# A change to a kernel

A Trainium2 kernel in Tile. Each change is traced through the code before it is run; then its result is given, and at the end why.

## The inputs

From the reference program:

~~~python
kernel_name = 'mk_adaln_d1_jaxref_r4_85f897'
~~~

The reference program's inputs, by name, type and shape:

~~~text
L0_attn_x: float32 [1, 2048, 1024]
L0_attn_Wq: float32 [1024, 1024]
L0_attn_Wk: float32 [1024, 256]
L0_attn_Wv: float32 [1024, 256]
L0_attn_Wo: float32 [1024, 1024]
L0_ffn_route_w: float32 [8, 1024]
L0_ffn_A: float32 [8, 16, 1024]
L0_ffn_Bw: float32 [8, 1024, 16]
L0_c: float32 [1, 1024]
L0_wmod: float32 [1024, 6144]
~~~

## The kernel

This version passes the check below. Parts that the changes do not touch are left out, as marked.

~~~python
import collections
import math
from contextlib import ExitStack
import concourse.bass as bass
import concourse.tile as tile
from concourse import mybir
from concourse.masks import make_identity
from concourse._compat import with_exitstack
F32 = mybir.dt.float32
BF16 = mybir.dt.bfloat16
AF = mybir.ActivationFunctionType
ALU = mybir.AluOpType
AX = mybir.AxisListType
PSUM = bass.MemoryType.PSUM
P = 128
T = 2048
D = 1024
NC = D // P
HD = 32
NG = 8
E, R = 8, 16
ER = E * R
QB = 512
NQB = T // QB
TB = 256
EPS = 1e-5
MASKED = -3.0e38
ROPE_BASE = 500000.0
NW = 5
# ... lines 30 to 39 stand in the diff
    "root": (0.0, "", (("act", 0.45),)),
    "step": (0.0, "", (("dve", 0.6),)),
    "apply": (0.0, "", (("act", 1.2),)),
    "mark": (0.0, "", ()),
    "flip": (0.45, "W", FLIP),
    "route": (0.95, "C", (("dve", 1.3),)),
    "flip_wh": (0.12, "W", (("act", 0.4),)),
# ... lines 47 to 49 left out
TAIL = (
    NORM + ("flip", "flip") + NORM + ("route", "flip", "flip", "flip_wh", "route", "low", "low_out")
    + ("flip_wh", "low", "low_out")
)
PRE = tuple(k for k in NORM for _ in range(2)) + ("mark",)
TO_ENGINE, TO_PE, BETWEEN = 0.25, 0.2, 0.15
class Plan:
    FIELDS = (
# ... lines 58 to 64 stand in the diff
ENGINE = {"dve": Plan.DVE, "act": Plan.ACT, "pool": Plan.POOL}
# ... lines 66 to 72 stand in the diff
    marks = [i for i, k in enumerate(trail) if k == "mark"] or [-1]
    used, freed = 0, 0
    at = []
    seen_marks = 0
    token = gates["taken"]
    tokens_for = {}
    if trail[: len(PRE)] == list(PRE):
        token += 2
        tokens_for[0] = token
    for p in parts:
# ... lines 83 to 85 left out
        if p.mark:
            wait = marks[seen_marks] + 1
            seen_marks += 1
        need.append(wait)
        at.append((used, freed, token))
        freed += p.frees
        if p.push[-len(PRE) :] == PRE or p.push[: len(PRE)] == PRE:
            token += 2
            tokens_for[len(trail) + (0 if p.push[: len(PRE)] == PRE else len(p.push) - len(PRE))] = token
        for k in p.push:
# ... lines 96 to 102 stand in the diff
        if form == "R":
            price = 0.225 if old != "R" else 0.03
        elif form == "C":
            price = 0.14 if old == "R" else 0.16 if old == "W" else 0.03
        else:
            price = 0.22 if old == "R" else 0.16 if old == "C" else 0.06
        s[FORM] = form
        at = s[PE] + price
        return ready if ready > at else at
    def use(s, engine, us, after):
# ... lines 113 to 123 left out
    def divide(s):
        s[LATER] -= 1
        if s[LATER]:
            done = use(s, DVE, 0.83, s[RD] + BETWEEN)
        else:
            s[DIVIDED] = use(s, POOL, 1.27, s[DVE] + 0.09 + BETWEEN)
        s[PATH] = ("V", s[PATH])
    def maxima(s):
        n, t, kc = ahead[s[MAXIMA]]
# ... lines 133 to 139 stand in the diff
            if kc == qb and not on_pe:
# ... lines 141 to 147 stand in the diff
        n = s[ROWS]
        s[PE] = start(s, "C", max(s[T0], s[MINUS][n])) + 0.3
        s[WORK] += 0.3
        done = use(s, ACT, 0.5, s[PE] + TO_ENGINE)
        read(s, done)
        s[MINUS] = s[MINUS][:n] + (done + TO_PE,) + s[MINUS][n + 1 :]
        s[ROWS] += 1
    def scores(s):
        n, kc = tiles[s[SCORED]]
        if kc == 0:
            s[NOW] = n
            flush(s)
        width = QB - max(0, kc * P - steps[n][0] * QB)
        s[PE] = start(s, "R", max(s[T0], s[T1], s[MINUS][n] - 0.00167 * width)) + 0.00209 * width
        s[WORK] += 0.00209 * width
        if kc >= 4 * steps[n][0]:
            s[PE] += 0.13
        free, s[ETS] = s[ETS][0], s[ETS][1:]
        after = max(s[PE] + TO_ENGINE, free)
        for pr in range(2):
# ... lines 168 to 174 stand in the diff
    def sums(s):
        i = s[SUMMED]
        n, kc = tiles[i]
        nk = 4 * (steps[n][0] + 1)
        width = QB - max(0, kc * P - steps[n][0] * QB)
        ready = et_ready(s, i)
        s[PE] = start(s, "C", max(ready + TO_PE, s[SUM_BANK] if kc == 0 else 0.0)) + 0.00167 * width
        s[WORK] += 0.00167 * width
        if kc == nk - 1:
            s[SUM_BANK] = use(s, ACT, 0.5, s[PE] + TO_ENGINE) + TO_PE
        adder, us = (DVE, 0.0043) if n == last_step else (POOL, 0.00875)
# ... lines 186 to 192 left out
    def shares(s):
        flush(s)
        n = s[SHARED]
        ready = max(s[T0], s[ACC] + TO_PE, et_ready(s, ends[n] - 1) + TO_PE)
        s[PE] = start(s, "C", ready) + 0.00167 * (QB + 384)
        s[WORK] += 0.00167 * (QB + 384)
        s[ACC_FREE] = s[PE] + TO_ENGINE
        free_et(s, s[PE], 2)
        s[RD] = use(s, ACT, 0.5, s[PE] + TO_ENGINE)
        read(s, s[RD])
        s[LATER] = 5
        s[SHARED] += 1
    def other(s):
# ... lines 206 to 212 stand in the diff
            ready = max(ready, s[PART] + TO_PE)
        if p.divided:
            ready = max(ready, s[DIVIDED] + TO_PE)
        s[PE] = start(s, p.form, ready) + p.cost
        s[WORK] += p.cost
        s[CREDIT] -= p.cost
        for _ in range(p.frees):
            s[QUEUE] = max(s[QUEUE], s[PE] + 0.3) + 1.5
# ... lines 221 to 227 stand in the diff
        s[FILL] += 1
    def evict(s, who):
        done, after = 0.0, s[PE] + TO_ENGINE
        for e, us in who:
            if e == "pool":
                use(s, POOL, us, done + BETWEEN)
            else:
                done = max(done, use(s, ENGINE[e], us, after))
        return done
# ... lines 237 to 243 stand in the diff
            s[BANK] = done + TO_PE
            s[PART] = max(s[PART], done)
            if trail[s[TRAIL]] == "low_out":
                s[TOKENS] += 1
        else:
            for e, took in who:
                s[PART] = use(s, ENGINE[e], took, s[PART] + BETWEEN)
        s[TRAIL] += 1
        s[PATH] = ("T", s[PATH])
    def choices(s):
        found = []
        free2 = max(s[T0], s[T1])
# ... lines 256 to 265 stand in the diff
            n, kc = tiles[s[SCORED]]
            if n < s[ROWS] and s[SCORED] - s[SUMMED] < 2 and not (s[SHARED] < n and kc > 1):
# ... lines 268 to 279 stand in the diff
            found.append((max(s[BANK], s[PART] + TO_PE), "T", follow))
        i = s[FILL]
        if i < len(parts):
            p = parts[i]
            if (
                p.when <= s[NOW] and need[i] <= s[TRAIL] and at[i][2] <= s[TOKENS]
                and len(s[COME]) >= at[i][0]
                and (s[CREDIT] > -3.0 or behind or s[OPEN])
# ... lines 288 to 293 stand in the diff
        due.append(starts[n + 1] + span * (kc + LEAD) / (4 * (steps[n][0] + 1)))
    due.append(len(ahead))
    s = [0.0] * len(Plan.FIELDS)
    s[FORM], s[OPEN] = "C", False
    for f in (MAXIMA, SCORED, SUMMED, ROWS, SHARED, FILL, TRAIL, LATER):
        s[f] = 0
    s[KNOWN] = known
# ... lines 301 to 307 stand in the diff
    WIDTH, GRAIN = 120, 0.4
    PACE_OTHER, PACE_MAXIMA = 0.3, 1.0
    waiting = {0: [s]}
    key = 0
    top = 0
    best = None
    while key <= top:
        states = waiting.pop(key, ())
        key += 1
# ... lines 317 to 319 left out
        for s in states:
# ... lines 321 to 324 left out
            mark = (s[MAXIMA], s[SCORED], s[SUMMED], s[ROWS], s[SHARED], s[FILL], s[TRAIL], s[FORM])
            if mark not in kept or lost < kept[mark][0]:
                kept[mark] = (lost, s)
        for _, s in sorted(kept.values(), key=lambda k: k[0])[:WIDTH]:
# ... lines 329 to 342 left out
            if not found:
                if s[TRAIL] < s[KNOWN] and not KINDS[trail[s[TRAIL]]][0]:
# ... lines 345 to 347 left out
                    waiting.setdefault(k if k >= key else key, []).append(s)
# ... lines 349 to 352 left out
            for ready, letter, act in found:
# ... lines 354 to 362 left out
                waiting.setdefault(k, []).append(new)
                if k > top:
                    top = k
    order = []
    path = best[PATH]
    while path:
        order.append(path[0])
        path = path[1]
# ... lines 371 to 388 left out
):
    nc = tc.nc
    ctx.enter_context(tc.manual_schedule())
    const = ctx.enter_context(tc.tile_pool(name="const", bufs=1))
    wpool = ctx.enter_context(tc.tile_pool(name="wpool", bufs=NW))
    xpool = ctx.enter_context(tc.tile_pool(name="xpool", bufs=NX))
    qpool = ctx.enter_context(tc.tile_pool(name="qpool", bufs=12))
    one = ctx.enter_context(tc.tile_pool(name="one", bufs=1))
    two = ctx.enter_context(tc.tile_pool(name="two", bufs=2))
    tiny = ctx.enter_context(tc.tile_pool(name="tiny", bufs=4))
    epool = ctx.enter_context(tc.tile_pool(name="epool", bufs=4))
    ps_s = ctx.enter_context(tc.tile_pool(name="ps_s", bufs=3, space=PSUM))
    ps_o = ctx.enter_context(tc.tile_pool(name="ps_o", bufs=1, space=PSUM))
# ... lines 402 to 421 left out
    nc.gpsimd.affine_select(
        out=causal, in_=causal, pattern=[[0, 1], [-1, P]], compare_op=ALU.is_ge,
        fill=MASKED, base=0, channel_multiplier=1,
# ... lines 425 to 436 left out
    for j in range(4):
        rows = slice(j * HD, (j + 1) * HD)
        for table, op, fill in ((pick, ALU.is_equal, 0.0), (later, ALU.is_ge, MASKED)):
# ... lines 440 to 450 left out
    sign = const.tile([P, 1], F32, name="sign")
    rot_sb = two.tile([P, 512], F32, tag="half", name="rot_sb", bufs=3)[:, :P]
    nc.scalar.dma_start(rot_sb, rot)
    nc.vector.tensor_reduce(sign, rot_sb, AX.X, ALU.add)
    nc.vector.tensor_scalar_mul(sign, sign, -1.0)
    ar_sb = const.tile([P, NC, ER + E], F32, name="ar_sb")
    bw_sb = const.tile([P, D], F32, name="bw_sb")
    gate = const.tile([P, D], F32, name="gate")
    mod_cols = {i: const.tile([P, NC], F32, tag=f"mod{i}", name=f"mod{i}") for i in (0, 1, 3, 4)}
    k_t = const.tile([P, 2, T], F32, name="k_t")
    v_sb = const.tile([P, T // P, NG, HD], F32, name="v_sb")
    q_t = {}
    class Stream:
        def __init__(self, pool, tag, depth):
# ... lines 465 to 472 stand in the diff
                load(t)
                self.tiles.append(t)
        def take(self, n=1):
            got = self.tiles[self.used : self.used + n]
            assert len(got) == n
            self.used += n
            return got
        def loaded(self):
            return self.used < len(self.tiles)
        def free(self, n=1):
            self.freed += n
            self.pump()
    weights = Stream(wpool, "w", NW)
    tokens = Stream(xpool, "x", NX)
    def want_wmod(i, half):
        for kp in range(NC // 2):
            col = i * D + half * 512
            src = wmod[kp * 2 * P : (kp + 1) * 2 * P, col : col + 512].rearrange(
# ... lines 491 to 496 stand in the diff
                src = w[kq * 512 : (kq + 1) * 512, :].rearrange("(k p) n -> p k n", p=P)
                weights.loads.append(([P, 4, 256], lambda t, s=src: nc.sync.dma_start(t, s)))
        for half in range(2):
            for kp in range(4):
                src = wq[kp * 2 * P : (kp + 1) * 2 * P, half * 512 : (half + 1) * 512].rearrange(
                    "(k p) n -> p k n", p=P
                )
                weights.loads.append(([P, 2, 512], lambda t, s=src: nc.sync.dma_start(t, s)))
    wo_quads = wo.rearrange("(a j h d) n -> a h j d n", a=2, j=4, h=4, d=HD)
    def want_wo(pairs):
        for nh in range(2):
            for mp in pairs:
                def load(t, nh=nh, mp=mp):
                    for i in range(2):
                        m = 2 * mp + i
                        nc.sync.dma_start(
                            t[:, i, :], wo_quads[m // 4, m % 4][:, :, nh * 512 : (nh + 1) * 512]
                        )
                weights.loads.append(([P, 2, 512], load))
    def want_token(t):
# ... lines 517 to 526 stand in the diff
    def by_columns(dst, left, right, start, stop):
        for j in range(4):
            rows = slice(j * HD, (j + 1) * HD)
            nc.tensor.matmul(dst[rows], left[:, rows], right, start=start, stop=stop)
    now = [-1]
    steps = [(qb, m) for qb in range(NQB) for m in range(NG)]
    def norm_stats(xt, name):
        stats = tiny.tile([P, 2, 6], F32, tag="stats", name=f"stats_{name}")
        for h in range(2):
            nc.vector.bn_stats(stats[:, h, :], xt[:, h * 512 : (h + 1) * 512])
# ... lines 537 to 543 left out
        nc.scalar.activation(r0, r0, AF.Exp, scale=-0.5)
# ... lines 545 to 565 left out
        nc.scalar.activation(xn, xt, AF.Identity, bias=off, scale=rstd)
# ... lines 567 to 575 left out
    def feature_major(dst, xn, kh, scale, shift, name):
        ps = bank(f"tr_{name}")
        for j in range(4):
            k = kh * 4 + j
            nc.tensor.transpose(ps[:, j * P : (j + 1) * P], xn[:, k * P : (k + 1) * P], ident)
        for j in range(4):
            k = kh * 4 + j
            modulate(dst[:, k, :], ps[:, j * P : (j + 1) * P], scale, shift, k)
    trail = []
    pause = (0.0, True)
    class Modulation:
# ... lines 587 to 593 stand in the diff
                Part(0.9, "W", True, (("dve", slow),), frees=4),
            ]
        def want(self):
            want_wmod(self.i, self.half)
        def pre(self):
            return []
        def main(self, following):
            i, half = self.i, self.half
            parts = weights.take(4)
# ... lines 603 to 611 left out
            rows = two.tile([P, 512], F32, tag="half", bufs=3, name=f"rows_{i}_{half}")
# ... lines 613 to 616 left out
            if i in mod_cols:
# ... lines 618 to 622 left out
                dst = mod_cols[i][:, half * 4 : half * 4 + 4]
# ... lines 624 to 627 left out
            else:
                nc.tensor.matmul(ps, ones_p, rows, start=True, stop=True)
                cols = slice(half * 512, (half + 1) * 512)
                sgn = two.tile([P, 512], F32, tag="half", bufs=3, name=f"gsgn_{i}_{half}")
                nc.vector.tensor_scalar(sgn, ps, 0.0, 2.0, ALU.is_ge, ALU.mult)
                nc.vector.tensor_scalar_add(sgn, sgn, -1.0)
                dst = gate[:, cols] if i == 2 else rows
                nc.vector.tensor_mul(dst, ps, sgn)
                nc.vector.scalar_tensor_tensor(dst, dst, 0.25, sgn, ALU.max, ALU.mult)
# ... lines 637 to 668 stand in the diff
            b = self.b
            def source(s):
                if s == 0 and not hasattr(self, "xt"):
                    self.xt = tokens.take(2)
                return self.xt[s]
            def finished():
                self.ready = True
            first, second = (
                norm_actions(lambda s=s: source(s), lambda s=s: source(s), f"a_{b}_{s}")
                for s in range(2)
# ... lines 679 to 777 stand in the diff
                for t in self.tiles:
                    for i in range(count):
                        last, kinds = i == count - 1, ()
                        if last and nh == 1:
                            if t == self.tiles[-2]:
                                kinds += push
                            if self.pairs[-1] == 3 and t in self.tiles[1::2]:
                                kinds += TAIL
                        out.append(
                            Part(
                                0.86, "C", last,
                                (("dve", 0.65), ("pool", 1.3)) if last else (),
                                chunks=len(self.pairs) if t == self.tiles[0] and i == 0 else 0,
                                frees=int(t == self.tiles[-1] and i % 2 == 1), push=kinds,
                                divided=i == 0, when=self.when,
                                token=1 if nh == 0 and i == 0 and self.pairs[0] == 0 else 0,
                            )
                        )
            return out
# ... lines 797 to 801 left out
        def pre(self):
            return []
        def main(self, following):
            count = len(self.pairs)
            for nh in range(2):
                w = weights.take(count)
                cols = slice(nh * 512, (nh + 1) * 512)
                for t in self.tiles:
# ... lines 810 to 814 left out
                    rows = slice(t % 4 * P, (t % 4 + 1) * P)
                    for i in range(2 * count):
                        m = 2 * self.pairs[0] + i
                        last = i == 2 * count - 1
# ... lines 819 to 853 left out
        xt = x1[t]
        st = {}
        def flip(kh):
            feature_major(h2(), xn(), kh, mod_cols[4], mod_cols[3], f"c_{t}_{kh}")
# ... lines 858 to 869 left out
            first = tiny.tile([P, 1], F32, tag="first", name=f"first_{t}")
# ... lines 871 to 896 left out
    def finale(step):
        w = weights.take(2)
        last = q_t[3, 3]
        sums = {}
# ... lines 901 to 909 left out
            tmp = two.tile([P, 512], F32, tag="half", name=f"az_{t}_{nh}", bufs=3)
# ... lines 911 to 913 left out
            et = epool.tile([P, 4, QB], F32, tag="et", name=f"spare_{t}")
# ... lines 915 to 962 left out
        issue(2, 6)
        issue(3, 4, 5)
        issue(1, 8, 9)
        issue(2, 7)
        issue(3, 6)
        issue(2, 8, 9)
# ... lines 969 to 988 stand in the diff
    def worker():
# ... lines 990 to 996 stand in the diff
            while item.when > now[0]:
                yield None, True
            yield from item.main(following)
            done.add(n)
    work = worker()
# ... lines 1002 to 1023 stand in the diff
        return [
            ps_s.tile([P, 2, QB], F32, tag="sc", name=f"{name}_{pr}") for pr in range(2)
        ]
    groups = [(j, slice(j * HD, (j + 1) * HD)) for j in range(4)]
    maxima = {}
    def maxima_units(n):
        qb, m = steps[n]
        def unit(t, kc):
            nk = QB if kc < qb else (t + 1) * P
# ... lines 1033 to 1036 left out
            on_pe = kc == qb == 0
# ... lines 1038 to 1058 left out
        units = [lambda t=t, kc=kc: unit(t, kc) for t in range(4) for kc in range(qb + 1)]
        return units
    def split_maxima(n):
        qb, m = steps[n]
# ... lines 1063 to 1071 left out
        ps = ps_s.tile([P, 2, QB], F32, tag="sc", name=f"nt_{n}")[:, 0, :]
# ... lines 1073 to 1078 left out
    class Attend:
# ... lines 1080 to 1110 left out
            et = epool.tile([P, 4, QB], F32, tag="et", name=f"et_{self.n}_{kc}")
# ... lines 1112 to 1117 left out
        def weighted_sum(self, kc):
            off, et = self.offset(kc), self.ets[kc]
            if kc == 0:
                self.po = ps_o.tile([P, QB], F32, tag="po", name=f"po_{self.n}")
# ... lines 1122 to 1129 left out
        def accumulate(self, kc):
            off, et = self.offset(kc), self.ets[kc]
            if kc == 1:
                self.acc = one.tile([P, 4, QB], F32, tag="acc", name=f"acc_{self.n}")
                first = self.ets[0]
# ... lines 1135 to 1139 left out
        def denominators(self):
            pd = ps_s.tile([P, 2, QB], F32, tag="sc", name=f"pd_{self.n}")[:, 0, :]
            parts = [(0, self.acc)]
            parts += [(self.offset(kc), self.ets[kc]) for kc in (self.nk - 2, self.nk - 1)]
            for i, (off, et) in enumerate(parts):
                for j, rows in groups:
                    nc.tensor.matmul(
                        pd[rows, off:], ones_p[:, :HD], et[:, j, off:],
                        start=(i == 0), stop=(i == 2),
                    )
            self.rd = one.tile([P, QB], F32, tag="rd", name=f"rd_{self.n}")
            nc.scalar.copy(self.rd, pd)
        def invert(self, i):
            part = self.rd[:, i * P : (i + 1) * P]
            nc.vector.reciprocal(part, part)
# ... lines 1155 to 1168 stand in the diff
        ahead += [(n, t, kc) for t in range(4) for kc in range(qb + 1)]
# ... lines 1170 to 1186 stand in the diff
    rates, at = [], 0
    for qb in range(NQB):
        nk = 4 * (qb + 1)
# ... lines 1190 to 1199 stand in the diff
    for letter in order:
        if letter == "V":
            later_on.pop(0)()
            continue
        if letter == "T":
            trail.pop(0)[1]()
            continue
        i = done_of[letter]
        done_of[letter] += 1
# ... lines 1209 to 1215 stand in the diff
            now[0] = n
            attend[n].weights(kc)
        elif letter == "P":
            n, kc = tiles[i]
            attend[n].weighted_sum(kc)
            attend[n].accumulate(kc)
        elif letter == "D":
            step = attend[i]
            step.denominators()
# ... lines 1225 to 1231 left out
    dense[0] = True
    now[0] = len(steps)
    finale(attend[-1])
def kernel(**inputs):
# ... lines 1236 to 1244 left out
    rows = np.arange(P) % (HD // 2)
# ... lines 1246 to 1267 left out
    for name, v in named.items():
        v = np.ascontiguousarray(v)
        arrays[f"in_{name}_dram"] = v
        args.append(
            nc.dram_tensor(
# ... lines 1273 to 1275 left out
    args.append(nc.dram_tensor("out_0_dram", (T, D), F32, kind="ExternalOutput").ap())
# ... lines 1277 to 1280 left out
~~~

## The check

Each version is built for the chip and then run in the instruction-level simulator with its race detector on. The run must end, and the outputs must be finite and agree with the reference within bounds. A version can fail by a data race, a semaphore race, a deadlock, NaN or inf, wrong values, a read of memory that it has not written, or a refusal by the build. The simulator fills memory that was never written with NaN and refuses most reads of bytes that still belong to an earlier tile. Tile gives a tile its slot at its first write; tiles of one tag take their slots in the order in which the code first writes them, while other ready work may be reordered; a deadlock over slots is found when the kernel is built. The race detector takes semaphore waits and drains, with what follows from them, as order. Queue order serves between TensorE's matmuls and transposes, except in the row-tile case below; on another engine it does not order a compute instruction's write after an earlier compute instruction's read, whatever the distance. It also counts as data races, when nothing orders them, two engines on one PSUM bank and 32-partition quadrant, reads included; two matmuls from different row tiles of one tiling mode into one bank and quadrant; and two Pool instructions in which different Q7 cores both read or both write the same 16 partitions, the cores being counted from each operand's start partition. A wait on an engine's compute instruction covers its earlier compute instructions. Most reads of SBUF or PSUM bytes last written under another tensor's name are refused, padding included.

## Change 1, to the kernel above

~~~diff
--- before.py
+++ after.py
@@ -30,10 +30,12 @@
 NX = 4
 LEAD = 3
 Part = collections.namedtuple(
-    "Part", "cost form last evict chunks frees mark push divided when token",
-    defaults=((), 0, 0, False, (), False, -1, 0),
+    "Part", "cost form last evict chunks frees mark push divided when token pair",
+    defaults=((), 0, 0, False, (), False, -1, 0, False),
 )
 FLIP = (("act", 0.9), ("dve", 0.8))
+TURN = (("dve", 1.4), ("pool", 2.6))
+PAIRED = 4
 NORM = ("stats", "root", "step", "apply")
 KINDS = {
     "stats": (0.0, "", (("dve", 1.6),)),
@@ -58,7 +60,7 @@
         "pe", "dve", "act", "pool", "form", "t0", "t1", "t2", "bank", "open", "part", "credit",
         "maxima", "scored", "summed", "rows", "shared", "fill", "trail", "known", "later", "rd",
         "divided", "ets", "sum_bank", "acc", "acc_free", "minus", "ready", "come", "queue", "now",
-        "tokens", "path", "work",
+        "tokens", "turned", "bank2", "path", "work",
     )
 for _i, _f in enumerate(Plan.FIELDS):
     setattr(Plan, _f.upper(), _i)
@@ -66,7 +68,7 @@
 def plan_order(parts, trail, steps, ahead, starts, tiles, ends, rates, gates):
     (PE, DVE, ACT, POOL, FORM, T0, T1, T2, BANK, OPEN, PART, CREDIT, MAXIMA, SCORED, SUMMED, ROWS,
      SHARED, FILL, TRAIL, KNOWN, LATER, RD, DIVIDED, ETS, SUM_BANK, ACC, ACC_FREE, MINUS, READY,
-     COME, QUEUE, NOW, TOKENS, PATH, WORK) = range(len(Plan.FIELDS))
+     COME, QUEUE, NOW, TOKENS, TURNED, BANK2, PATH, WORK) = range(len(Plan.FIELDS))
     trail = list(trail)
     known = len(trail)
     need = []
@@ -96,7 +98,8 @@
             if k == "mark":
                 marks.append(len(trail))
             trail.append(k)
-    phase_ends = gates["ends"]
+    unit_needs = gates["units"]
+    sums_need = gates["sums"]
     last_step = len(steps) - 1
     def start(s, form, ready):
         old = s[FORM]
@@ -133,7 +136,10 @@
         qb = steps[n][0]
         nk = QB if kc < qb else (t + 1) * P
         on_pe = kc == qb == 0
-        s[PE] = start(s, "R", max(s[T0], s[T1])) + 0.00167 * nk + (0.4 if on_pe else 0.0)
+        ready, turned = max(s[T0], s[T1]), unit_needs[s[MAXIMA]][1]
+        if turned:
+            ready = max(ready, s[TURNED][turned - 1] + TO_PE)
+        s[PE] = start(s, "R", ready) + 0.00167 * nk + (0.4 if on_pe else 0.0)
         s[WORK] += 0.00167 * nk
         for pr in range(2):
             after = s[PE] + TO_ENGINE
@@ -141,7 +147,7 @@
                 after = use(s, DVE, 0.4, after)
             read(s, use(s, DVE, 0.07 + 0.00208 * nk, after))
         s[MAXIMA] += 1
-        if s[MAXIMA] == starts[n + 1]:
+        if s[MAXIMA] - 1 == final[n]:
             done = use(s, POOL, 1.3, use(s, DVE, 0.15, 0.0) + BETWEEN)
             s[MINUS] = s[MINUS] + (done + TO_PE,)
     def rows(s):
@@ -168,7 +174,7 @@
             done = use(s, ACT, 0.07 + 0.00166 * width, after)
             read(s, done)
         s[READY] = s[READY][1:] + (done,)
-        s[CREDIT] = min(s[CREDIT], 4.0) + rates[s[SCORED]]
+        s[CREDIT] += rates[s[SCORED]]
         s[SCORED] += 1
     def et_ready(s, i):
         return s[READY][i - s[SCORED] + 4]
@@ -206,7 +212,7 @@
         i = s[FILL]
         p = parts[i]
         used, freed, _ = at[i]
-        ready = 0.0 if s[OPEN] else s[BANK]
+        ready = 0.0 if s[OPEN] else s[BANK2] if p.pair else max(s[BANK], s[BANK2])
         if p.chunks:
             ready = max(ready, s[COME][used - 1])
         if p.mark:
@@ -221,7 +227,11 @@
             s[COME] = s[COME] + (s[QUEUE] + 2.5,)
         s[OPEN] = not p.last
         if p.last:
+            if p.pair:
+                s[BANK2] = s[BANK]
             s[BANK] = evict(s, p.evict) + TO_PE
+            if p.evict == TURN:
+                s[TURNED] = s[TURNED] + (s[POOL],)
         if p.token < 0:
             s[TOKENS] += 1
         s[KNOWN] += len(p.push)
@@ -237,7 +247,7 @@
     def follow(s):
         us, form, who = KINDS[trail[s[TRAIL]]]
         if us:
-            s[PE] = start(s, form, max(s[BANK], s[PART] + TO_PE)) + us
+            s[PE] = start(s, form, max(s[BANK], s[BANK2], s[PART] + TO_PE)) + us
             s[WORK] += us
             s[CREDIT] -= us
             done = evict(s, who)
@@ -256,10 +266,7 @@
         m = s[MAXIMA]
         if m < len(ahead):
             n = ahead[m][0]
-            qb = steps[n][0]
-            first = m == starts[n] and steps[n][1] == 0
-            last = m + 1 == starts[n + 1]
-            if not (first and s[FILL] < phase_ends[qb]) and not (last and s[ROWS] < n):
+            if s[FILL] >= unit_needs[m][0] and not (m == final[n] and s[ROWS] < n):
                 if m - due[s[SCORED]] < 3:
                     found.append((free2, "M", maxima))
         if s[SCORED] < len(tiles):
@@ -268,12 +275,12 @@
                 found.append((max(free2, s[MINUS][n] - 0.8), "S", scores))
         if s[SUMMED] < s[SCORED]:
             n, kc = tiles[s[SUMMED]]
-            if not (s[SHARED] < n and kc == 1):
+            if not (s[SHARED] < n and kc == 1) and s[FILL] >= sums_need[s[SUMMED] > 0]:
                 found.append((et_ready(s, s[SUMMED]) + TO_PE, "P", sums))
         if s[SHARED] < last_step and s[SUMMED] >= ends[s[SHARED]]:
             found.append((max(s[T0], s[ACC] + TO_PE), "D", shares))
         r = s[ROWS]
-        if r < len(steps) and s[MAXIMA] >= starts[r + 1]:
+        if r < len(steps) and s[MAXIMA] > final[r]:
             found.append((max(s[T0], s[MINUS][r]), "R", rows))
         behind = s[SCORED] == len(tiles)
         if s[TRAIL] < s[KNOWN] and KINDS[trail[s[TRAIL]]][0] and not s[OPEN]:
@@ -288,6 +295,7 @@
             ):
                 found.append((0.0 if s[OPEN] else s[BANK], "F", other))
         return found
+    final = {n: m for m, (n, _, _) in enumerate(ahead)}
     due = []
     for n, kc in tiles:
         span = starts[n + 2] - starts[n + 1] if n < last_step else 0.0
@@ -301,7 +309,10 @@
     s[ETS] = (0.0,) * 4
     s[MINUS] = ()
     s[READY] = (0.0,) * 4
-    s[COME] = tuple(2.0 * i for i in range(NW))
+    s[COME] = (0.0,) * NW
+    s[CREDIT] = gates["credit"]
+    s[TURNED] = gates["turned"]
+    s[DVE], s[POOL], s[T2] = gates["busy"]
     s[NOW] = 0
     s[TOKENS] = gates["tokens"]
     s[PATH] = None
@@ -465,8 +476,8 @@
             self.pool, self.tag, self.depth = pool, tag, depth
             self.loads, self.tiles = [], []
             self.freed = self.used = 0
-        def pump(self):
-            while len(self.tiles) < min(len(self.loads), self.freed + self.depth):
+        def pump(self, most=1 << 30):
+            while len(self.tiles) < min(len(self.loads), self.freed + self.depth, most):
                 n = len(self.tiles)
                 shape, load = self.loads[n]
                 t = self.pool.tile(shape, F32, tag=self.tag, name=f"{self.tag}_{n}")
@@ -491,6 +502,25 @@
                 "(k p) n -> p k n", p=P
             )
             weights.loads.append(([P, 2, 512], lambda t, s=src: nc.sync.dma_start(t, s)))
+    resident = {}
+    def load_resident(kh):
+        rows = slice(kh * 512, (kh + 1) * 512)
+        t = epool.tile([P, 4, QB], F32, tag="et", name=f"vk_{kh}")
+        for i, w in enumerate((wv, wk)):
+            nc.sync.dma_start(
+                t[:, :, i * TB : (i + 1) * TB], w[rows, :].rearrange("(k p) n -> p k n", p=P)
+            )
+        resident["vk", kh] = t
+        for half in range(2):
+            for kp in (2 * kh, 2 * kh + 1):
+                t = qpool.tile([P, 2, QB], F32, tag="q", name=f"wq_{half}_{kp}")
+                nc.sync.dma_start(
+                    t,
+                    wq[kp * 2 * P : (kp + 1) * 2 * P, half * 512 : (half + 1) * 512].rearrange(
+                        "(k p) n -> p k n", p=P
+                    ),
+                )
+                resident["q", half, kp] = t
     def want_qkv():
         for w in (wv, wk):
             for kq in range(2):
@@ -517,10 +547,13 @@
         tokens.loads.append(
             ([P, D], lambda s, t=t: nc.sync.dma_start(s, x[t * P : (t + 1) * P, :]))
         )
-    dense = [True]
+    dense = [False]
+    pair = [True]
     count = [0]
     def bank(name):
         count[0] += 1
+        if pair[0] and count[0] % 2:
+            return ps_o.tile([P, QB], F32, tag="po", name=f"{name}_{count[0]}")
         if dense[0] and count[0] % 4:
             return ps_s.tile([P, 2, QB], F32, tag="sc", name=f"{name}_{count[0]}")[:, 0, :]
         return ps_f.tile([P, QB], F32, tag="f", name=f"{name}_{count[0]}")
@@ -587,7 +620,7 @@
         when = -1
         def __init__(self, i, half):
             self.i, self.half = i, half
-        def plan(self, first, push):
+        def plan(self, push):
             slow = 0.2 if self.i in mod_cols else 2.4
             return [
                 Part(1.7, "C", True, (("dve", 0.7),), chunks=4, push=push),
@@ -637,32 +670,61 @@
                 if i == 5:
                     nc.vector.tensor_mul(bw_sb[:, cols], bw_sb[:, cols], dst)
             yield 0.9, True
+    cs_of = {}
+    def load_rotation(b, n=1):
+        cols = slice(b * TB, (b + n) * TB)
+        if n == 1:
+            cs = one.tile([P, 2, TB], F32, tag="cs", name=f"cs_{b}")
+        else:
+            cs = one.tile([P, 4, QB], F32, tag="acc", name=f"cs_{b}")[:, :2, :]
+        nc.sync.dma_start(cs[:, 0, :], cos[:, cols])
+        nc.sync.dma_start(cs[:, 1, :], sin[:, cols])
+        for i in range(n):
+            cs_of[b + i] = cs[:, :, i * TB : (i + 1) * TB]
+        return cs
+    def sign_rotation(cs):
+        nc.scalar.activation(cs[:, 1, :], cs[:, 1, :], AF.Identity, scale=sign)
+    def rotary(ps, dst, b, name):
+        cs = cs_of[b]
+        tcos = two.tile([P, 2, TB], F32, tag="half", name=f"tcos_{name}", bufs=3)
+        swap = two.tile([P, 2, TB], F32, tag="half", name=f"swap_{name}", bufs=3)
+        ps3 = ps.rearrange("p (a n) -> p a n", a=2)
+        nc.vector.tensor_mul(tcos, ps3, cs[:, 0:1, :].to_broadcast([P, 2, TB]))
+        nc.vector.stream_shuffle(
+            swap.rearrange("p a n -> p (a n)"), ps, mask=[(i + HD // 2) % HD for i in range(HD)]
+        )
+        nc.gpsimd.tensor_mul(swap, swap, cs[:, 1:2, :].to_broadcast([P, 2, TB]))
+        nc.gpsimd.tensor_add(dst, tcos, swap)
     class Project:
         def __init__(self, b):
             self.b = b
             self.ready = False
             self.when = -1 if b < 2 else 0
-        def plan(self, first, push):
-            turn = (("dve", 1.4), ("pool", 2.6))
+            self.chunks = {}
+        def plan(self, push):
+            held = self.b < 2
             out = []
             for i in range(4):
-                out.append(Part(0.45, "W", True, FLIP, mark=(i == 0), token=-(i % 2)))
+                out.append(Part(0.45, "W", True, FLIP, mark=(i == 0), token=-(i % 2), pair=held))
             for kind in range(6):
                 for i in range(16):
                     last = i == 15
-                    if kind < 2:
+                    if held:
+                        chunks = frees = 0
+                    elif kind < 2:
                         chunks, frees = (2 if i == 0 else 0), int(i >= 8 and i % 4 == 3)
                     else:
                         chunks = 4 if kind % 2 == 0 and i == 0 else 0
                         frees = int(kind % 2 == 1 and i >= 8 and i % 2 == 1)
-                    evict = () if not last else turn if kind else (("act", 0.5),)
+                    evict = () if not last else TURN if kind else (("act", 0.5),)
                     out.append(
                         Part(0.43, "C", last, evict, chunks=chunks, frees=frees,
-                             push=push if last and not kind else ())
+                             push=push if last and not kind else (), pair=held and kind < PAIRED)
                     )
             return out
         def want(self):
-            want_qkv()
+            if self.b >= 2:
+                want_qkv()
             for s in range(2):
                 want_token(2 * self.b + s)
         def pre(self):
@@ -679,99 +741,129 @@
             )
             mixed = [a for pair in zip(first, second) for a in pair]
             return mixed + [("mark", finished)]
+        def take(self, kind, n, part=0):
+            if self.b >= 2:
+                self.chunks[kind] = weights.take(n)
+        def free(self):
+            if self.b >= 2:
+                weights.free()
+        def value_weights(self, k):
+            if self.b < 2:
+                return resident["vk", k // 4][:, k % 4, :TB]
+            return self.chunks["v"][k // 4][:, k % 4, :]
+        def key_weights(self, k, a):
+            if self.b < 2:
+                return resident["vk", k // 4][:, k % 4, TB + a * P : TB + (a + 1) * P]
+            return self.chunks["k"][k // 4][:, k % 4, a * P : (a + 1) * P]
+        def query_weights(self, half, k, col):
+            t = resident["q", half, k // 2] if self.b < 2 else self.chunks["q"][k // 2]
+            return t[:, k % 2, col : col + HD]
+        def start(self):
+            self.h_t = one.tile([P, NC, TB], F32, tag="h_t", name=f"h_t_{self.b}")
+        def flip(self, s, kh):
+            feature_major(
+                self.h_t[:, :, s * P : (s + 1) * P], self.xt[s], kh, mod_cols[1], mod_cols[0],
+                f"a_{self.b}_{s}_{kh}",
+            )
+        def first(self, part, k):
+            return k == 0 and (part == 0 or self.b > 0)
+        def last(self, part, k):
+            return k == NC - 1 and (part == 1 or self.b > 0)
+        def value(self, ps, s, k):
+            by_columns(
+                ps[:, s * TB : (s + 1) * TB], self.h_t[:, k, s * P : (s + 1) * P],
+                self.value_weights(k), start=self.first(s, k), stop=self.last(s, k),
+            )
+        def keep_values(self, ps):
+            b = self.b
+            nc.scalar.copy(
+                v_sb[:, 2 * b : 2 * b + 2, :, :], ps.rearrange("p (s g d) -> p s g d", s=2, d=HD)
+            )
+        def key(self, ps, a, k):
+            by_columns(
+                ps[:, a * TB : (a + 1) * TB], self.key_weights(k, a), self.h_t[:, k, :],
+                start=self.first(a, k), stop=self.last(a, k),
+            )
+        def keep_keys(self, ps):
+            b = self.b
+            rotary(ps, k_t[:, :, b * TB : (b + 1) * TB], b, f"k_{b}")
+        def query(self, ps, half, h, k):
+            a = h % 2
+            for j in range(4):
+                nc.tensor.matmul(
+                    ps[j * HD : (j + 1) * HD, a * TB : (a + 1) * TB],
+                    self.query_weights(half, k, j * P + h * HD), self.h_t[:, k, :],
+                    start=self.first(a, k), stop=self.last(a, k),
+                )
+        def query_tiles(self, half, hp):
+            key = (self.b // 2, 2 * half + hp)
+            if self.b % 2 == 0:
+                q_t[key] = qpool.tile([P, 2, QB], F32, tag="q", name=f"q_{key[0]}_{key[1]}")
+        def keep_queries(self, ps, half, hp):
+            b = self.b
+            o = (b % 2) * TB
+            dst = q_t[b // 2, 2 * half + hp][:, :, o : o + TB]
+            rotary(ps, dst, b, f"q_{b}_{half}_{hp}")
         def main(self, following):
             b = self.b
             while not self.ready:
                 yield pause
-            cols = slice(b * TB, (b + 1) * TB)
-            cs = one.tile([P, 2, TB], F32, tag="cs", name=f"cs_{b}")
-            nc.sync.dma_start(cs[:, 0, :], cos[:, cols])
-            nc.sync.dma_start(cs[:, 1, :], sin[:, cols])
-            h_t = one.tile([P, NC, TB], F32, tag="h_t", name=f"h_t_{b}")
+            if b >= 2:
+                cs = load_rotation(b)
+            self.start()
             for s in range(2):
                 for kh in range(2):
-                    feature_major(
-                        h_t[:, :, s * P : (s + 1) * P], self.xt[s], kh, mod_cols[1], mod_cols[0],
-                        f"a_{b}_{s}_{kh}",
-                    )
+                    self.flip(s, kh)
+                    if kh == 1:
+                        tokens.free()
                     yield 0.45, True
-                tokens.free()
-            nc.scalar.activation(cs[:, 1, :], cs[:, 1, :], AF.Identity, scale=sign)
-            w = weights.take(2)
+            if b >= 2:
+                sign_rotation(cs)
+            self.take("v", 2)
             ps = bank(f"pv_{b}")
             for s in range(2):
                 for k in range(NC):
-                    by_columns(
-                        ps[:, s * TB : (s + 1) * TB], h_t[:, k, s * P : (s + 1) * P],
-                        w[k // 4][:, k % 4, :], start=(k == 0), stop=(k == NC - 1),
-                    )
+                    self.value(ps, s, k)
                     if s == 1 and k % 4 == 3:
-                        weights.free()
+                        self.free()
                     last = s == 1 and k == NC - 1
                     if last:
-                        nc.scalar.copy(
-                            v_sb[:, 2 * b : 2 * b + 2, :, :],
-                            ps.rearrange("p (s g d) -> p s g d", s=2, d=HD),
-                        )
+                        self.keep_values(ps)
                         following()
                     yield 0.43, last
-            def rotary(ps, dst, name):
-                tcos = two.tile([P, 2, TB], F32, tag="half", name=f"tcos_{name}", bufs=3)
-                swap = two.tile([P, 2, TB], F32, tag="half", name=f"swap_{name}", bufs=3)
-                ps3 = ps.rearrange("p (a n) -> p a n", a=2)
-                nc.vector.tensor_mul(
-                    tcos, ps3, cs[:, 0:1, :].to_broadcast([P, 2, TB])
-                )
-                nc.vector.stream_shuffle(
-                    swap.rearrange("p a n -> p (a n)"), ps,
-                    mask=[(i + HD // 2) % HD for i in range(HD)],
-                )
-                nc.gpsimd.tensor_mul(swap, swap, cs[:, 1:2, :].to_broadcast([P, 2, TB]))
-                nc.gpsimd.tensor_add(dst, tcos, swap)
-            w = weights.take(2)
+            self.take("k", 2)
             ps = bank(f"pk_{b}")
             for a in range(2):
                 for k in range(NC):
-                    by_columns(
-                        ps[:, a * TB : (a + 1) * TB], w[k // 4][:, k % 4, a * P : (a + 1) * P],
-                        h_t[:, k, :], start=(k == 0), stop=(k == NC - 1),
-                    )
+                    self.key(ps, a, k)
                     if a == 1 and k % 4 == 3:
-                        weights.free()
+                        self.free()
                     last = a == 1 and k == NC - 1
                     if last:
-                        rotary(ps, k_t[:, :, cols], f"k_{b}")
+                        self.keep_keys(ps)
                     yield 0.43, last
             for half in range(2):
-                w = weights.take(4)
+                self.take("q", 4)
                 for hp in range(2):
-                    key = (b // 2, 2 * half + hp)
-                    if b % 2 == 0:
-                        q_t[key] = qpool.tile([P, 2, QB], F32, tag="q", name=f"q_{key[0]}_{key[1]}")
+                    self.query_tiles(half, hp)
+                    if 2 + 2 * half + hp >= PAIRED:
+                        pair[0] = False
                     ps = bank(f"pq_{b}_{half}_{hp}")
                     for a in range(2):
-                        h = 2 * hp + a
                         for k in range(NC):
-                            for j in range(4):
-                                col = j * P + h * HD
-                                nc.tensor.matmul(
-                                    ps[j * HD : (j + 1) * HD, a * TB : (a + 1) * TB],
-                                    w[k // 2][:, k % 2, col : col + HD], h_t[:, k, :],
-                                    start=(k == 0), stop=(k == NC - 1),
-                                )
-                            if h == 3 and k % 2 == 1:
-                                weights.free()
+                            self.query(ps, half, 2 * hp + a, k)
+                            if hp == a == 1 and k % 2 == 1:
+                                self.free()
                             last = a == 1 and k == NC - 1
                             if last:
-                                o = (b % 2) * TB
-                                rotary(ps, q_t[key][:, :, o : o + TB], f"q_{b}_{half}_{hp}")
+                                self.keep_queries(ps, half, hp)
                             yield 0.43, last
     x1 = {}
     class Output:
         def __init__(self, tiles, pairs=range(4)):
             self.tiles, self.pairs = tiles, pairs
             self.when = tiles[0] // 4 * NG + 2 * pairs[-1] + 3
-        def plan(self, first, push):
+        def plan(self, push):
             out = []
             count = 2 * len(self.pairs)
             for nh in range(2):
@@ -969,20 +1061,19 @@
         issue(3, 7, 8, 9)
     def outputs(block):
         return [Output([4 * block + 2 * i, 4 * block + 2 * i + 1]) for i in range(2)]
-    opening = Project(0)
-    start_items = [Modulation(i, half) for i in (1, 0) for half in range(2)]
-    start_items += [opening, Project(1)]
+    opening, second = Project(0), Project(1)
+    start_items = [Modulation(i, half) for half in range(2) for i in (1, 0)]
     early, late = outputs(0)
     m = {(i, half): Modulation(i, half) for i in (2, 3, 4, 5) for half in range(2)}
     phases = [
-        [Project(2), Project(3)],
+        [second, Project(2), Project(3)],
         [m[2, 0], Project(4), m[2, 1], m[4, 0], Project(5), m[4, 1], m[3, 0]],
         [m[3, 1], m[5, 0], m[5, 1], early, late, Project(6), Project(7)],
         outputs(1) + outputs(2)
         + [Output(range(12, 16), range(0, 2)), Output(range(12, 16), range(2, 3))],
     ]
     items = start_items + [i for ph in phases for i in ph]
-    for i in items:
+    for i in start_items + [opening] + items[len(start_items) :]:
         i.want()
     want_wo(range(3, 4))
     done = set()
@@ -990,7 +1081,7 @@
         for n, item in enumerate(items):
             nxt = items[n + 1] if n + 1 < len(items) else None
             def following(nxt=nxt):
-                if nxt is not None and nxt is not opening:
+                if nxt is not None and nxt is not second:
                     pre = nxt.pre()
                     if pre:
                         trail.extend(pre)
@@ -1002,22 +1093,65 @@
     def advance():
         step = next(work, None)
         return None if step is None or step[0] is None else step
-    def fill():
-        for _ in range(4):
+    def fill(n=1):
+        for _ in range(n + 4):
             step = advance()
             assert step is not None
-            if step[0]:
+            n -= bool(step[0])
+            if not n:
                 return step[0]
         raise AssertionError("the next part of an item cannot be issued yet")
-    def finish_items(last):
-        while last not in done:
-            step = advance()
-            if step is None:
-                return
-            if step[1]:
-                for _ in range(2):
-                    if trail:
-                        trail.pop(0)[1]()
+    def open_up():
+        tokens.pump(2)
+        weights.pump()
+        for _, act in opening.pre():
+            act()
+        fill(2)
+        load_resident(0)
+        tokens.pump()
+        cs = load_rotation(0, 2)
+        fill(2)
+        opening.start()
+        for s in range(2):
+            opening.flip(s, 0)
+        sign_rotation(cs)
+        for _, act in second.pre():
+            act()
+        full = [ps_s.tile([P, 2, QB], F32, tag="sc", name=f"open_{i}") for i in range(3)]
+        banks = [t[:, j, :] for t in full for j in range(2)]
+        def values(kh):
+            for s in range(2):
+                for k in range(4 * kh, 4 * kh + 4):
+                    opening.value(banks[0], s, k)
+        def keys(kh):
+            for a in range(2):
+                for k in range(4 * kh, 4 * kh + 4):
+                    opening.key(banks[1], a, k)
+        def queries(kh, i):
+            for a in range(2):
+                for k in range(4 * kh, 4 * kh + 4):
+                    opening.query(banks[2 + i], i // 2, 2 * (i % 2) + a, k)
+        values(0)
+        keys(0)
+        queries(0, 0)
+        fill(2)
+        load_resident(1)
+        for i in range(4):
+            opening.query_tiles(i // 2, i % 2)
+        queries(0, 1)
+        fill(2)
+        queries(0, 2)
+        for s in range(2):
+            opening.flip(s, 1)
+            tokens.free()
+        queries(0, 3)
+        values(1)
+        opening.keep_values(banks[0])
+        keys(1)
+        opening.keep_keys(banks[1])
+        for i in range(4):
+            queries(1, i)
+            opening.keep_queries(banks[2 + i], i // 2, i % 2)
     def quad(m, qb):
         return q_t[qb, m // 2][:, m % 2, :]
     def score_tiles(name):
@@ -1155,14 +1289,9 @@
         def divide(self):
             q = quad(self.m, self.qb)
             nc.gpsimd.tensor_mul(q, q, self.rd)
-    tokens.pump()
-    weights.pump()
-    for _, act in opening.pre():
-        act()
-    finish_items(len(start_items) - 1)
+    open_up()
     nc.scalar.dma_start(ar_sb, ar.rearrange("(k p) n -> p k n", p=P))
     nc.scalar.dma_start(bw_sb, bw)
-    dense[0] = False
     now[0] = 0
     ahead, units = [], []
     for n, (qb, m) in enumerate(steps):
@@ -1170,17 +1299,21 @@
         units += maxima_units(n)
     starts = [min(i for i, a in enumerate(ahead) if a[0] == n) for n in range(len(steps))]
     starts.append(len(ahead))
+    sooner = [0, 1, 4, 5, 2, 3, 6, 7]
+    ahead[:8], units[:8] = [ahead[i] for i in sooner], [units[i] for i in sooner]
+    final = {n: i for i, (n, _, _) in enumerate(ahead)}
     tiles = [(n, kc) for n in range(len(steps)) for kc in range(4 * (steps[n][0] + 1))]
     attend = [Attend(n) for n in range(len(steps))]
     ends = [sum(s.nk for s in attend[: n + 1]) for n in range(len(steps))]
-    parts, phase_ends, costs = [], [0], []
+    parts, phase_ends, costs, held = [], [0], [], {}
     for qb, ph in enumerate(phases):
         for item in ph:
             k = items.index(item) + 1
             nxt = items[k] if k < len(items) else None
-            parts += item.plan(k, PRE if isinstance(nxt, Project) else ())
+            held[item] = len(parts)
+            parts += item.plan(PRE if isinstance(nxt, Project) else ())
         phase_ends.append(len(parts))
-        new = parts[phase_ends[-2] :]
+        new = parts[held[items[items.index(second) + 1]] if qb == 0 else phase_ends[-2] :]
         costs.append(
             sum(p.cost for p in new) + sum(KINDS[k][0] for p in new for k in p.push)
         )
@@ -1190,10 +1323,26 @@
         due = ends[NG * (qb + 1) - 1] - (nk + LEAD if qb < NQB - 1 else 0)
         rates += [costs[qb] / (due - at)] * (due - at)
         at = due
-    gates = {"ends": phase_ends, "tokens": tokens.freed + NX, "taken": tokens.used}
+    needs = []
+    projects = [i for i in items if isinstance(i, Project) and i is not opening]
+    for n, t, kc in ahead:
+        qb, m = steps[n]
+        b = 2 * qb + t // 2
+        if b == 0:
+            needs.append((0, 0))
+            continue
+        upto = held[projects[b - 1]] + 4 + 16 * (3 + m // 2)
+        needs.append((upto, sum(p.evict == TURN for p in parts[:upto])))
+    gates = {
+        "units": needs, "sums": (held[second] + 4 + 16 * PAIRED, held[projects[1]]),
+        "tokens": tokens.freed + NX, "taken": tokens.used,
+        "busy": (1.7, 5.5, 2.0), "turned": (),
+        "credit": sum(p.cost for p in parts[: held[projects[1]]]),
+    }
     order, plan = plan_order(
         parts, [k for k, _ in trail], steps, ahead, starts, tiles, ends, rates, gates
     )
+    print("MODEL", {f: (round(plan[i],1) if isinstance(plan[i],float) else plan[i]) for i,f in enumerate(Plan.FIELDS) if f not in ("path","come","minus")}); print("ORDER","".join(order))
     later_on = []
     done_of = dict.fromkeys("MSPDRF", 0)
     filled = 0
@@ -1209,7 +1358,7 @@
         if letter == "M":
             units[i]()
             n = ahead[i][0]
-            if i + 1 == starts[n + 1]:
+            if i == final[n]:
                 split_maxima(n)
         elif letter == "S":
             n, kc = tiles[i]
~~~

### Trace

1. Hunks in order.
- Part gains `pair`; TURN and PAIRED=4 are added.
- Plan gains TURNED and BANK2.
- `phase_ends` gives way to `units` and `sums` gates.
- The model timing, initial state and credit change.
- `Stream.pump` takes a cap.
- `load_resident` puts wv/wk in epool tag "et" (2 tiles) and wq in qpool tag "q" (8 tiles).
- `bank` alternates "po" with "f" while `pair[0]`; `dense` starts False.
- Rotation for blocks 0 and 1 sits in the "acc" tag.
- Project is split into methods, with new start/stop flags for b=0.
- `start_items` is reordered and `opening` leaves `items`.
- `open_up` replaces `finish_items` and holds three "sc" tiles.
- `ahead[:8]` is permuted and `final` replaces `starts[n+1]`.
- Gates are computed, and a print is added.

2. Modulation order. `feature_major(…, kh=0)` reads columns k=0..3 of `mod_cols[1]` and `mod_cols[0]`. The items are (1,0),(0,0),(1,1),(0,1), each with two parts in `plan`. The first `fill(2)` runs (1,0) and the second (0,0), before `opening.flip(s, 0)`. The next two run (1,1) and (0,1), before `flip(s, 1)`. `dst = mod_cols[i][:, half * 4 : half * 4 + 4]` is therefore written before each read. `fill(2)` allows 6 steps and needs 2.

3. Streams. Wants run over start_items, opening, then the rest, so weight tiles 0..15 belong to modulation. `take(4)` finds 5, then 9, 13 and 17 loaded. Tokens: `pump(2)` loads x_0 and x_1; `pump()` makes four; `second.pre()` takes tiles 2 and 3. Two `tokens.free()` calls follow the last transposes of x_0 and x_1, giving freed=2 and six tiles. The plan has taken=4 and tokens=6; Project(2)'s PRE needs 6. Consistent.

4. Do the b=0 flags break accumulation? values(0) writes s=0, k=0..3, with start at k=0 in each of four quadrants, then s=1, k=0..3 with no start. The Trainium skill, "PSUM — Partial Sum Buffer", says first_mm clears the whole 2 KiB bank over the quadrants written, and a matmul without it overwrites where the bit is clear. Columns 256..511 are thus overwritten at k=0 and added to at k=1. values(1) has no start, so s=0, k=4 adds onto set bits. Keys and queries follow the same pattern in banks 1..5. A restart for part 1 would have been harmless to part 0's sum only in the old order; here `first` withholds it. Stop comes only on part 1, and that page gives last_mm no effect. No sum is lost.

5. PSUM space and collisions. Three [P,2,QB] tiles take 6 banks; "po" and "f" take the other two. In the opening, PE writes one of the six while ACT or DVE evicts another. Flips and modulation use po/f only. Each `banks` entry is its own bank, evicted after its last matmul.

6. Can "po" deadlock against `po_0`? `pair[0] = False` is set at 2+2*1+0=4, so kinds 0..3 may use po. The first sum needs FILL >= 0+4+64=68, which is precisely the end of kind 3. After that Project uses "f". Closed by `sums_need[s[SUMMED] > 0]`.

7. Slots of "et" (4): vk_0 and vk_1 hold two. Scoring requires SCORED-SUMMED<2, so et_0_0 and et_0_1 take the free two. et_0_2 needs the first sum, hence FILL>=68; the last key read of vk is at part 4+32=36. A slot is free. The model's ETS of four free slots is optimistic in time only.

8. Slot of "acc" (1): `cs_0` is read by rotary until part 100 of second. `acc_0` is created in accumulate(1), at SUMMED=1, where the gate is held[projects[1]]=100. Every reader is issued by then.

9. Slots of "q" (12): 8 wq plus q_t[0,0..3] make 12. q_t[1,*] comes in Project(2), after second's last query matmul. q_t[2,*] takes the remaining wq slots, and q_t[3,*] needs four slots of q_t[0,*], as 16 block tiles always did. h_t_1 follows the last read of h_t_0 in code order.

10. Data of the resident operands. wv rows 0..511 become [P,4,256] in columns 0..255, wk in 256..511; `TB + a*P` selects keys. `k // 4` chooses vk_0/vk_1 and k%4 the row. wq uses k//2 in 0..3, k%2. values(0), keys(0) and queries(0,·) touch k<4, all loaded by load_resident(0); k>=4 follows load_resident(1). The rotation covers columns 0..511; `cs_of[1]` is 256..511, signed once by `sign_rotation(cs)`.

11. Permuted maxima. ahead[:8] becomes n0t0, n0t1, n1t0, n1t1, n0t2, n0t3, n1t2, n1t3; final[0]=5, final[1]=7. t<2 needs tokens 0..255, made by opening. For t=2, m=0: upto=4+48=52, past the v, k and first q kinds. For m=1, m//2=0, also 52. In the middle, n=8, t=0: b=2, projects[1], kinds through q0. The last, n=31, t=3: b=7, m//2=3, all six kinds. `turned` counts TURN parts below upto, so TURNED is long enough when FILL reaches it. Two steps' maxima storage is now open at once; the allocation is in lines left out (1033 to 1058), so its slot count cannot be settled.

12. Planner bookkeeping. The trail is empty, so marks=[-1] and second's mark waits for index 0; Project(2)'s mark comes from the pushed PRE. `following` skips `second`, whose pre has run and set ready. FIELDS and the unpacking agree in order. Initial credit equals second's cost, so its 100 parts can be issued before any sum; no starvation appears. The print reads only fields and letters.

13. Legality. rotary keeps the same engines: DVE reads PSUM, Pool works in SBUF only. keep_values copies by ACT. No new engine touches PSUM.

14. Weighing. No failure follows from printed lines. The riskiest new accesses are the unstarted second-half accumulation, closed by `first` and the bank-wide clear, and `acc_0` over `cs_0`, closed by the sums gate. The residue is the hidden maxima slot count, which would show as a build deadlock. The forecast is a pass.

Verdict before the run: it passes the check (chance of passing: 77 in 100).

### Result

The version passed the check.

## Why change 1 passed

A near version deadlocked:

~~~text
DeadlockException: Deadlock detected!
Tile open_1_337 (needed by I-476, InstMatmult from kernel.py::789) is waiting for a slot of tag 'sc' of pool 'ps_s' (bufs=3); all of that tag's slots are held by open_0_334, open_0_335, open_1_336.
Tile w_17_513 (needed by I-514, InstDMACopy from kernel.py::528) is waiting for a slot of tag 'w' of pool 'wpool' (bufs=5); all of that tag's slots are held by w_12_270, w_13_441, w_14_443, w_15_449, w_16_451.
If the tiles on a line above must be live at the same time, raise bufs= for their tag or give some of them another tag.
  line 1424, in kernel: with tile.TileContext(nc) as tc:
~~~

From that version to this one:

~~~diff
--- before.py
+++ after.py
@@ -766,8 +766,12 @@
                 f"a_{self.b}_{s}_{kh}",
             )
+        def first(self, part, k):
+            return k == 0 and (part == 0 or self.b > 0)
+        def last(self, part, k):
+            return k == NC - 1 and (part == 1 or self.b > 0)
         def value(self, ps, s, k):
             by_columns(
                 ps[:, s * TB : (s + 1) * TB], self.h_t[:, k, s * P : (s + 1) * P],
-                self.value_weights(k), start=(k == 0), stop=(k == NC - 1),
+                self.value_weights(k), start=self.first(s, k), stop=self.last(s, k),
             )
         def keep_values(self, ps):
@@ -779,5 +783,5 @@
             by_columns(
                 ps[:, a * TB : (a + 1) * TB], self.key_weights(k, a), self.h_t[:, k, :],
-                start=(k == 0), stop=(k == NC - 1),
+                start=self.first(a, k), stop=self.last(a, k),
             )
         def keep_keys(self, ps):
@@ -790,5 +794,5 @@
                     ps[j * HD : (j + 1) * HD, a * TB : (a + 1) * TB],
                     self.query_weights(half, k, j * P + h * HD), self.h_t[:, k, :],
-                    start=(k == 0), stop=(k == NC - 1),
+                    start=self.first(a, k), stop=self.last(a, k),
                 )
         def query_tiles(self, half, hp):
@@ -1114,8 +1118,6 @@
         for _, act in second.pre():
             act()
-        banks = [
-            ps_s.tile([P, 2, QB], F32, tag="sc", name=f"open_{i}")[:, j, :]
-            for i in range(3) for j in range(2)
-        ]
+        full = [ps_s.tile([P, 2, QB], F32, tag="sc", name=f"open_{i}") for i in range(3)]
+        banks = [t[:, j, :] for t in full for j in range(2)]
         def values(kh):
             for s in range(2):
~~~

The rule, from the message and the code: `ps_s` has bufs=3, and each live tile of tag "sc" holds a slot, whatever its name. `open_up` needs six accumulators together: `queries(0, 3)` is issued before any of them is evicted. The line `full = [ps_s.tile(...) for i in range(3)]` makes three tiles of two banks, and `banks = [t[:, j, :] for t in full for j in range(2)]` cuts six views from them.

The near version called `ps_s.tile` inside the double comprehension, so six tiles were asked for. Its message lists `open_0_334`, `open_0_335` and `open_1_336` as holders and `open_1_337` as waiting at a matmul. No holder could be released, because each sum's second half comes after that matmul. The `w_17_513` wait is likely a consequence: the last modulation weights are read by later matmuls.

The other delicate place is two interleaved halves in one bank. `return k == 0 and (part == 0 or self.b > 0)` gives `opening` one start per bank and quadrant. The PSUM skill page says a second start would clear the first half's bits, so its k=4 matmul would overwrite. That failure is not run.

On a chip. No chip run of this version is shown, and a pass in the simulator leaves that open.

The trace in hindsight. Step 5 decides it: "Three [P,2,QB] tiles take 6 banks", and `banks` only slices them; the near deadlock shows that this count matters. Step 4 closes the accumulation risk from `first` and the PSUM page. Recounted and right: 68, 36, 100 and 52 parts, 12 "q" slots, six token tiles, final[0]=5. Step 5's single "f" bank rests on a left-out pool line, though six "sc" banks and one "po" leave room for only one. Step 11 left the maxima slot count open; the pass settles that no deadlock arises there, since the build would have found it.

To carry over. When a change holds several PSUM accumulators of one tag open at once, count their `tile()` calls against `bufs`, not the distinct names or the banks used. Where two column halves of one bank are interleaved, check that only the first matmul in each quadrant of that bank has start set.
